# Deeper software pipeline for the table look-up steps: two steps of lead and three slots for the split projections and one-hot rows

A Trainium2 kernel in raw Bass, reviewed for correctness before it was run.

## The reference

~~~python
import numpy as np
import jax
import jax.numpy as jnp
def _softmax(x, axis=-1):
    return jax.nn.softmax(x, axis=axis)
def _gelu(x):
    return jax.nn.gelu(x, approximate=True)
def _silu(x):
    return jax.nn.silu(x)
def _sigmoid(x):
    return jax.nn.sigmoid(x)
def _layernorm(x, axis=-1, eps=1e-05):
    m = jnp.mean(x, axis=axis, keepdims=True)
    v = jnp.var(x, axis=axis, keepdims=True)
    return (x - m) / jnp.sqrt(v + eps)
def _scatter_add(tgt, idx, src, axis=0):
    return tgt.at[idx].add(src)
def _segment_sum(src, seg, n):
    return jax.ops.segment_sum(src, seg, n)
kernel_name = 'mk_rec_standalone_d1_rec_r8_263416'
def setup_inputs(seed: int=0):
    np.random.seed(seed)
    _w = jnp.asarray
    def _rec_inputs():
        import jax
        import jax.numpy as jnp
        _rk = jax.random.key(seed)
        r_dense_x = -0.00338568 + 1.0005 * jax.random.normal(jax.random.fold_in(_rk, 1), (2048, 13), jnp.float32)
        r_sparse_x = jnp.stack([jax.random.randint(jax.random.fold_in(jax.random.fold_in(_rk, 2), 0), (2048,), 2, 12500, jnp.int32), jax.random.randint(jax.random.fold_in(jax.random.fold_in(_rk, 2), 1), (2048,), 1, 99999, jnp.int32), jax.random.randint(jax.random.fold_in(jax.random.fold_in(_rk, 2), 2), (2048,), 0, 12500, jnp.int32), jax.random.randint(jax.random.fold_in(jax.random.fold_in(_rk, 2), 3), (2048,), 5, 12500, jnp.int32), jax.random.randint(jax.random.fold_in(jax.random.fold_in(_rk, 2), 4), (2048,), 20, 99993, jnp.int32), jax.random.randint(jax.random.fold_in(jax.random.fold_in(_rk, 2), 5), (2048,), 0, 99993, jnp.int32), jax.random.randint(jax.random.fold_in(jax.random.fold_in(_rk, 2), 6), (2048,), 2, 99999, jnp.int32), jax.random.randint(jax.random.fold_in(jax.random.fold_in(_rk, 2), 7), (2048,), 2, 99995, jnp.int32), jax.random.randint(jax.random.fold_in(jax.random.fold_in(_rk, 2), 8), (2048,), 0, 99999, jnp.int32), jax.random.randint(jax.random.fold_in(jax.random.fold_in(_rk, 2), 9), (2048,), 2, 99986, jnp.int32), jax.random.randint(jax.random.fold_in(jax.random.fold_in(_rk, 2), 10), (2048,), 4, 99999, jnp.int32), jax.random.randint(jax.random.fold_in(jax.random.fold_in(_rk, 2), 11), (2048,), 15, 99999, jnp.int32), jax.random.randint(jax.random.fold_in(jax.random.fold_in(_rk, 2), 12), (2048,), 0, 99989, jnp.int32), jax.random.randint(jax.random.fold_in(jax.random.fold_in(_rk, 2), 13), (2048,), 5, 99990, jnp.int32), jax.random.randint(jax.random.fold_in(jax.random.fold_in(_rk, 2), 14), (2048,), 2, 99996, jnp.int32), jax.random.randint(jax.random.fold_in(jax.random.fold_in(_rk, 2), 15), (2048,), 3, 99994, jnp.int32), jax.random.randint(jax.random.fold_in(jax.random.fold_in(_rk, 2), 16), (2048,), 0, 99998, jnp.int32), jax.random.randint(jax.random.fold_in(jax.random.fold_in(_rk, 2), 17), (2048,), 13, 99998, jnp.int32), jax.random.randint(jax.random.fold_in(jax.random.fold_in(_rk, 2), 18), (2048,), 10, 12498, jnp.int32), jax.random.randint(jax.random.fold_in(jax.random.fold_in(_rk, 2), 19), (2048,), 0, 99999, jnp.int32), jax.random.randint(jax.random.fold_in(jax.random.fold_in(_rk, 2), 20), (2048,), 0, 99995, jnp.int32), jax.random.randint(jax.random.fold_in(jax.random.fold_in(_rk, 2), 21), (2048,), 1, 99998, jnp.int32), jax.random.randint(jax.random.fold_in(jax.random.fold_in(_rk, 2), 22), (2048,), 1, 99997, jnp.int32), jax.random.randint(jax.random.fold_in(jax.random.fold_in(_rk, 2), 23), (2048,), 2, 99989, jnp.int32), jax.random.randint(jax.random.fold_in(jax.random.fold_in(_rk, 2), 24), (2048,), 6, 12500, jnp.int32), jax.random.randint(jax.random.fold_in(jax.random.fold_in(_rk, 2), 25), (2048,), 2, 99995, jnp.int32)], axis=1)
        return (r_dense_x, r_sparse_x)
    r_dense_x, r_sparse_x = _rec_inputs()
    def _L0_rec_setup():
        import jax, jax.numpy as jnp
        import numpy as np
        B, F, D, DENSE, CARD = (2048, 26, 64, 13, 12500)
        H_BOT, H_TOP = (8, 16)
        key = jax.random.key(seed)
        ks = jax.random.split(key, 12)
        dense_x = jax.random.normal(ks[0], (B, DENSE), dtype=jnp.float32)
        sparse_x = jax.random.randint(ks[1], (B, F), 0, CARD, dtype=jnp.int64)
        tables = jax.random.normal(ks[2], (F, CARD, D), dtype=jnp.float32) * 0.01
        w1 = jax.random.normal(ks[3], (DENSE, H_BOT), dtype=jnp.float32) * (1.0 / np.sqrt(DENSE))
        b1 = jnp.zeros((H_BOT,), dtype=jnp.float32)
        w2 = jax.random.normal(ks[4], (H_BOT, D), dtype=jnp.float32) * (1.0 / np.sqrt(H_BOT))
        b2 = jnp.zeros((D,), dtype=jnp.float32)
        top_in = F * D + D
        tw1 = jax.random.normal(ks[5], (top_in, H_TOP), dtype=jnp.float32) * (1.0 / np.sqrt(top_in))
        tb1 = jnp.zeros((H_TOP,), dtype=jnp.float32)
        tw2 = jax.random.normal(ks[6], (H_TOP, 1), dtype=jnp.float32) * (1.0 / np.sqrt(H_TOP))
        tb2 = jnp.zeros((1,), dtype=jnp.float32)
        return {'dense_x': dense_x, 'sparse_x': sparse_x, 'tables': tables, 'w1': w1, 'b1': b1, 'w2': w2, 'b2': b2, 'tw1': tw1, 'tb1': tb1, 'tw2': tw2, 'tb2': tb2}
    _L0_rec_all = _L0_rec_setup()
    _L0_rec_in = {k: v for k, v in _L0_rec_all.items() if k in ('tables', 'w1', 'b1', 'w2', 'b2', 'tw1', 'tb1', 'tw2', 'tb2')}
    del _L0_rec_all
    return {'r_dense_x': r_dense_x, 'r_sparse_x': r_sparse_x, 'L0_rec_tables': _L0_rec_in['tables'], 'L0_rec_w1': _L0_rec_in['w1'], 'L0_rec_b1': _L0_rec_in['b1'], 'L0_rec_w2': _L0_rec_in['w2'], 'L0_rec_b2': _L0_rec_in['b2'], 'L0_rec_tw1': _L0_rec_in['tw1'], 'L0_rec_tb1': _L0_rec_in['tb1'], 'L0_rec_tw2': _L0_rec_in['tw2'], 'L0_rec_tb2': _L0_rec_in['tb2']}
def reference(r_dense_x, r_sparse_x, L0_rec_tables, L0_rec_w1, L0_rec_b1, L0_rec_w2, L0_rec_b2, L0_rec_tw1, L0_rec_tb1, L0_rec_tw2, L0_rec_tb2):
    import jax
    import jax.numpy as jnp
    def _L0_rec_ref(dense_x, sparse_x, tables, w1, b1, w2, b2, tw1, tb1, tw2, tb2):
        import jax, jax.numpy as jnp
        import numpy as np
        B, F, D, DENSE, CARD = (2048, 26, 64, 13, 12500)
        H_BOT, H_TOP = (8, 16)
        dense_out = jnp.maximum(dense_x @ w1 + b1, 0.0) @ w2 + b2
        emb = jax.vmap(lambda t, idx: t[idx], in_axes=(0, 1), out_axes=1)(tables, sparse_x)
        interaction = jnp.concatenate([emb.reshape(emb.shape[0], -1), dense_out], axis=1)
        logits = jnp.maximum(interaction @ tw1 + tb1, 0.0) @ tw2 + tb2
        return jax.nn.sigmoid(logits)
    y = _L0_rec_ref(r_dense_x, r_sparse_x, L0_rec_tables, L0_rec_w1, L0_rec_b1, L0_rec_w2, L0_rec_b2, L0_rec_tw1, L0_rec_tb1, L0_rec_tw2, L0_rec_tb2)
    return y
_drawn_inputs = setup_inputs
def setup_inputs(seed=0):
    import zlib
    import numpy as np
    out = dict(_drawn_inputs(seed))
    spreads = {'L0_rec_b1': (0.0, 0.8), 'L0_rec_b2': (0.0, 2.0), 'L0_rec_tb1': (0.0, 0.271)}
    factors = {'r_dense_x': 3.165, 'L0_rec_tables': 28.457, 'L0_rec_w1': 2.884, 'L0_rec_w2': 3.049}
    for name, (base, spread) in spreads.items():
        noise = np.random.default_rng([zlib.crc32(name.encode()), seed]).standard_normal(out[name].shape)
        drawn = base * np.exp(spread * noise) if base else spread * noise
        out[name] = jnp.asarray(drawn.astype(out[name].dtype))
    for name, factor in factors.items():
        out[name] = (out[name] * factor).astype(out[name].dtype)
    return out
~~~

## The kernel before

This version passed the check below.

~~~python
import concourse.bass as bass
from concourse import mybir
from contextlib import ExitStack
def embedding_mlp_kernel(nc, dense_x, sparse_x, tables, w1, b1, w2, b2, tw1, tb1, tw2, tb2, out):
    f32, bf16, i32, u32 = mybir.dt.float32, mybir.dt.bfloat16, mybir.dt.int32, mybir.dt.uint32
    ALU = mybir.AluOpType
    ACT = mybir.ActivationFunctionType
    AX = mybir.AxisListType
    P = 128
    B, DENSE = dense_x.shape
    F, CARD, D = tables.shape
    H_BOT, H_TOP = w1.shape[1], tw1.shape[1]
    TILES = B // P
    BANK = 512
    BANKS = B // BANK
    PER_BANK = BANK // P
    DMA = 16
    LOOKED_UP = 6
    GATHERED = F - LOOKED_UP
    CHUNKS = GATHERED * D // P
    RING = 2 * CHUNKS
    ALL_CHUNKS = TILES * CHUNKS
    RUN = 4
    BLOCK = RUN * P
    BLOCKS = CARD // BLOCK
    REST = (CARD - BLOCKS * BLOCK) // RUN
    H = P // H_TOP
    GROUP_BLOCKS = H // RUN
    GROUP_ROWS = GROUP_BLOCKS * BLOCK
    GROUPS = -(-CARD // GROUP_ROWS)
    PAIRS = RUN * D // P
    STEPS = LOOKED_UP * GROUPS
    SPLITS = 3
    DIGITS = 3
    LO, G1, HH = range(DIGITS)
    assert GROUP_ROWS == 1024 and BLOCK == 512 and REST * RUN + BLOCKS * BLOCK == CARD
    def extent(g):
        blocks = min(GROUP_BLOCKS, BLOCKS + 1 - g * GROUP_BLOCKS)
        return (REST if g * GROUP_BLOCKS + blocks > BLOCKS else P), blocks
    def place(j):
        s, i = divmod(j, GROUPS)
        return s, {GROUPS - 1: GROUPS - 2, GROUPS - 2: GROUPS - 1}.get(i, i), i
    sparse_v = sparse_x.rearrange("(p t) f -> p (t f)", t=TILES)
    dense_v = dense_x.rearrange("(p t) k -> p (t k)", t=TILES)
    rows_v = tables.rearrange("f c d -> (f c) d")
    out_v = out.rearrange("(p t) o -> p (t o)", t=TILES)
    digits_dram = nc.dram_tensor("digits_dram", [LOOKED_UP, DIGITS * B], bf16, kind="Internal").ap()
    ctx = ExitStack()
    with ctx:
        def sb(name, shape, dt=f32):
            return ctx.enter_context(nc.sbuf_tensor(name, shape, dt))
        def pb(name):
            return ctx.enter_context(nc.psum_tensor(name, [P, BANK], f32))
        def sem(name):
            return ctx.enter_context(nc.semaphore(name))
        sparse_sb = sb("sparse_sb", [P, TILES * F], i32)
        dense_sb = sb("dense_sb", [P, TILES * DENSE])
        w1_sb = sb("w1_sb", [DENSE, H_BOT])
        b1_sb = sb("b1_sb", [H_BOT, 1])
        w2_sb = sb("w2_sb", [H_BOT, D])
        b2_sb = sb("b2_sb", [D, 1])
        tw1_emb = sb("tw1_emb", [P, CHUNKS, H_TOP])
        tw1_dense = sb("tw1_dense", [D, H_TOP])
        tw1_pair = sb("tw1_pair", [P, LOOKED_UP, 2 * H_TOP])
        tb1_row = sb("tb1_row", [1, TILES, H_TOP])
        tw2_all = sb("tw2_all", [P, TILES, H_TOP])
        tb2_sb = sb("tb2_sb", [P, 1])
        identity = sb("identity", [P, P])
        ones_row = sb("ones_row", [1, P])
        field_base = sb("field_base", [P, TILES, F])
        partition = sb("partition", [P, 1], i32)
        partition_f = sb("partition_f", [P, 1])
        part_h = sb("part_h", [P, 1], i32)
        part_unit = sb("part_unit", [P, 1], i32)
        part_h_f = sb("part_h_f", [P, 1])
        part_unit_f = sb("part_unit_f", [P, 1])
        unit = sb("unit", [P, H_TOP])
        add_h = sb("add_h", [P, H_TOP])
        wrap = sb("wrap", [P, TILES * F])
        wrapped = sb("wrapped", [P, TILES * F])
        row_index = sb("row_index", [P, TILES * F], i32)
        local = sb("local", [P, TILES, LOOKED_UP], i32)
        digit_i = sb("digit_i", [P, 4, TILES, LOOKED_UP], i32)
        digit_f = sb("digit_f", [P, TILES, DIGITS, LOOKED_UP])
        digit_rows = sb("digit_rows", [DIGITS * LOOKED_UP, B], bf16)
        digit_bc = sb("digit_bc", [P, 2, DIGITS * B], bf16)
        xT = sb("xT", [DENSE, BANK])
        bottomT = sb("bottomT", [H_BOT, BANK])
        dense_outT = sb("dense_outT", [D, B])
        emb = sb("emb", [P, RING, P])
        embT = sb("embT", [P, 2, P])
        table = sb("table", [P, 2, BLOCKS + 1, RUN * D])
        tableT = sb("tableT", [P, BANK])
        residual = sb("residual", [P, P])
        parts = sb("parts", [P, 2, SPLITS, P], bf16)
        key = sb("key", [P, 2, B], bf16)
        onehot = sb("onehot", [P, 2, B], bf16)
        picked = sb("picked", [P, B])
        weighted = sb("weighted", [P, TILES, H_TOP])
        logits = sb("logits", [P, TILES])
        result = sb("result", [P, TILES])
        hidden_ps = pb("hidden_ps")
        looked_ps = [pb(f"looked_ps{q}") for q in range(BANKS)]
        tableT_ps = pb("tableT_ps")
        embT_ps = pb("embT_ps")
        projected_ps = pb("projected_ps")
        sparse_loaded = sem("sparse_loaded")
        dense_loaded = sem("dense_loaded")
        bottom_weights = sem("bottom_weights")
        top_weights = sem("top_weights")
        head_weights = sem("head_weights")
        pair_zeroed = sem("pair_zeroed")
        base_ready = sem("base_ready")
        identity_zeroed = sem("identity_zeroed")
        identity_ready = sem("identity_ready")
        constants = sem("constants")
        dve_step = sem("dve_step")
        index_ready = sem("index_ready")
        digits_ready = sem("digits_ready")
        digits_in_psum = sem("digits_in_psum")
        digit_rows_ready = sem("digit_rows_ready")
        digits_stored = sem("digits_stored")
        digits_loaded = [sem(f"digits_loaded{k}") for k in range(2)]
        table_loaded = [sem(f"table_loaded{k}") for k in range(2)]
        bottom_in_psum = sem("bottom_in_psum")
        bottom_ready = sem("bottom_ready")
        gathered = [sem(f"gathered{r}") for r in range(RING)]
        emb_transposed = sem("emb_transposed")
        embT_ready = sem("embT_ready")
        table_transposed = sem("table_transposed")
        tableT_ready = sem("tableT_ready")
        projected = sem("projected")
        high_ready = sem("high_ready")
        residual_ready = sem("residual_ready")
        middle_ready = sem("middle_ready")
        parts_ready = sem("parts_ready")
        key_ready = sem("key_ready")
        onehot_ready = sem("onehot_ready")
        step_done = sem("step_done")
        picked_ready = sem("picked_ready")
        picked_added = sem("picked_added")
        hidden_ready = sem("hidden_ready")
        logits_ready = sem("logits_ready")
        result_ready = sem("result_ready")
        stored = sem("stored")
        TABLE_LOADS = 2
        BOTTOM_STAGES = 3
        def fill(sem_value):
            return sem_value * DMA
        block = ctx.enter_context(nc.Block())
        @block.sync
        def _(sp):
            def load_table(s):
                rows = tables[GATHERED + s]
                sp.dma_start(table[:, s % 2, 0:BLOCKS, :],
                             rows[0:BLOCKS * BLOCK, :].rearrange("(q p r) d -> p q (r d)", p=P, r=RUN))\
                  .then_inc(table_loaded[s % 2], DMA)
                sp.dma_start(table[0:REST, s % 2, BLOCKS, :],
                             rows[BLOCKS * BLOCK:CARD, :].rearrange("(p r) d -> p (r d)", r=RUN))\
                  .then_inc(table_loaded[s % 2], DMA)
            def load_digits(s):
                sp.dma_start(digit_bc[:, s % 2, :], digits_dram[s:s + 1, :].to_broadcast([P, DIGITS * B]))\
                  .then_inc(digits_loaded[s % 2], DMA)
            sp.dma_start(sparse_sb[:, :], sparse_v).then_inc(sparse_loaded, DMA)
            sp.dma_start(dense_sb[:, :], dense_v).then_inc(dense_loaded, DMA)
            load_table(0)
            sp.wait_ge(digit_rows_ready, BANKS)
            sp.dma_start(digits_dram.rearrange("s (g b) -> g s b", g=DIGITS), digit_rows[:, :])\
              .then_inc(digits_stored, DMA)
            sp.wait_ge(digits_stored, DMA)
            load_digits(0)
            load_table(1)
            load_digits(1)
            for s in range(2, LOOKED_UP):
                sp.wait_ge(table_transposed, (s - 1) * GROUPS)
                load_table(s)
                sp.wait_ge(picked_ready, (s - 1) * BANKS)
                load_digits(s)
            sp.wait_ge(result_ready, 1)
            sp.dma_start(out_v, result[:, :]).then_inc(stored, DMA)
            sp.wait_ge(stored, DMA)
        @block.gpsimd
        def _(pool):
            pool.iota(field_base[:, :, :], [[0, TILES], [CARD, F]], base=0, channel_multiplier=0,
                      allow_small_or_imprecise_dtypes=True).then_inc(base_ready, 1)
            pool.memset(identity[:, :], 0.0).then_inc(identity_zeroed, 1)
            pool.wait_ge(identity_zeroed, 1)
            pool.affine_select(out=identity[:, :], in_=identity[:, :], compare_op=ALU.not_equal, fill=1.0,
                               base=0, pattern=[[-1, P]], channel_multiplier=1).then_inc(identity_ready, 1)
            pool.iota(partition[:, :], [[0, 1]], base=0, channel_multiplier=1).then_inc(constants, 1)
            pool.iota(unit[:, :], [[1, H_TOP]], base=0, channel_multiplier=0,
                      allow_small_or_imprecise_dtypes=True).then_inc(constants, 1)
            for n in range(ALL_CHUNKS):
                tile, c = divmod(n, CHUNKS)
                if n < 2 * CHUNKS and c == 0:
                    pool.wait_ge(index_ready, tile + 1)
                if n >= RING:
                    pool.wait_ge(emb_transposed, n - RING + 1)
                for e in range(P // D):
                    f = c * (P // D) + e
                    pool.indirect_dma_start(
                        out=emb[:, n % RING, e * D:(e + 1) * D], out_offset=None, in_=rows_v,
                        in_offset=bass.IndirectOffsetOnAxis(
                            ap=row_index[:, tile * F + f:tile * F + f + 1].bitcast(u32), axis=0),
                    ).then_inc(gathered[n % RING], DMA)
        @block.scalar
        def _(act):
            act.dma_start(w1_sb[:, :], w1).then_inc(bottom_weights, DMA)
            act.dma_start(b1_sb[:, :], b1.rearrange("(h o) -> h o", o=1)).then_inc(bottom_weights, DMA)
            act.dma_start(w2_sb[:, :], w2).then_inc(bottom_weights, DMA)
            act.dma_start(b2_sb[:, :], b2.rearrange("(h o) -> h o", o=1)).then_inc(bottom_weights, DMA)
            act.dma_start(tw1_dense[:, :], tw1[F * D:F * D + D, :]).then_inc(top_weights, DMA)
            act.dma_start(tb1_row[:, :, :], tb1.rearrange("(o t h) -> o t h", o=1, t=1)
                          .to_broadcast([1, TILES, H_TOP])).then_inc(top_weights, DMA)
            act.dma_start(tw1_emb[:, :, :], tw1[0:GATHERED * D, :].rearrange("(c p) h -> p c h", p=P))\
               .then_inc(top_weights, DMA)
            act.wait_ge(pair_zeroed, 1)
            for e in range(2):
                act.dma_start(tw1_pair[e * D:(e + 1) * D, :, e * H_TOP:(e + 1) * H_TOP],
                              tw1[GATHERED * D:F * D, :].rearrange("(s d) h -> d s h", d=D))\
                   .then_inc(top_weights, DMA)
            act.dma_start(tw2_all[:, :, :], tw2.rearrange("(p t h) o -> p t (h o)", p=1, t=1)
                          .to_broadcast([P, TILES, H_TOP])).then_inc(head_weights, DMA)
            act.dma_start(tb2_sb[:, :], tb2.rearrange("(p o) -> p o", p=1).to_broadcast([P, 1]))\
               .then_inc(head_weights, DMA)
            for q in range(BANKS):
                act.wait_ge(digits_in_psum, q + 1)
                act.activation(digit_rows[:, q * BANK:(q + 1) * BANK], looked_ps[q][0:DIGITS * LOOKED_UP, :],
                               ACT.Copy).then_inc(digit_rows_ready, 1)
            def table_steps(j):
                act.wait_ge(table_transposed, j + 1)
                act.activation(tableT[:, :], tableT_ps[:, :], ACT.Copy).then_inc(tableT_ready, 1)
            def high(j):
                act.wait_ge(projected, j + 1)
                if j >= 2:
                    act.wait_ge(step_done, j - 1)
                act.activation(parts[:, j % 2, 0, :], projected_ps[:, (j % 2) * P:(j % 2 + 1) * P], ACT.Copy)\
                   .then_inc(high_ready, 1)
            def middle(j):
                act.wait_ge(residual_ready, j + 1)
                act.activation(parts[:, j % 2, 1, :], residual[:, :], ACT.Copy).then_inc(middle_ready, 1)
            def chunk(n):
                act.wait_ge(emb_transposed, n + 1)
                act.activation(embT[:, n % 2, :], embT_ps[:, (n % 2) * P:(n % 2 + 1) * P], ACT.Copy)\
                   .then_inc(embT_ready, 1)
            table_steps(0)
            high(0)
            middle(0)
            for j in range(STEPS):
                if j + 1 < STEPS:
                    table_steps(j + 1)
                chunk(2 * j)
                if j + 1 < STEPS:
                    high(j + 1)
                chunk(2 * j + 1)
                if j + 1 < STEPS:
                    middle(j + 1)
            for n in range(2 * STEPS, ALL_CHUNKS):
                chunk(n)
            act.wait_ge(head_weights, fill(2))
            act.wait_ge(logits_ready, 1)
            act.activation(result[:, :], logits[:, :], ACT.Sigmoid, bias=tb2_sb[:, 0:1]).then_inc(result_ready, 1)
        @block.vector
        def _(dve):
            done = [0]
            def link(instruction):
                done[0] += 1
                instruction.then_inc(dve_step, 1)
                dve.wait_ge(dve_step, done[0])
            dve.memset(tw1_pair[:, :, :], 0.0).then_inc(pair_zeroed, 1)
            dve.wait_ge(sparse_loaded, DMA)
            dve.wait_ge(base_ready, 1)
            base = field_base[:, :, :].rearrange("p t f -> p (t f)")
            for a, b in ((0, F), (F, TILES * F)):
                link(dve.tensor_scalar(wrap[:, a:b], sparse_sb[:, a:b], 0.0, float(CARD), ALU.is_lt, ALU.mult))
                link(dve.scalar_tensor_tensor(wrapped[:, a:b], sparse_sb[:, a:b], float(-CARD), wrap[:, a:b],
                                              ALU.max, ALU.add))
                dve.scalar_tensor_tensor(row_index[:, a:b], wrapped[:, a:b], float(CARD - 1), base[:, a:b],
                                         ALU.min, ALU.add).then_inc(index_ready, 1)
            link(dve.tensor_scalar(local[:, :, :],
                                   wrapped[:, :].rearrange("p (t f) -> p t f", f=F)[:, :, GATHERED:F],
                                   float(CARD - 1), None, ALU.min))
            g_i, lo_i, h1_i, h0_i = (digit_i[:, k, :, :] for k in range(4))
            link(dve.tensor_scalar(g_i, local[:, :, :], 10, None, ALU.logical_shift_right))
            link(dve.tensor_scalar(lo_i, local[:, :, :], 2, P - 1, ALU.logical_shift_right, ALU.bitwise_and))
            link(dve.tensor_scalar(h1_i, local[:, :, :], 7, RUN, ALU.logical_shift_right, ALU.bitwise_and))
            link(dve.tensor_scalar(h0_i, local[:, :, :], RUN - 1, None, ALU.bitwise_and))
            dve.tensor_scalar(digit_f[:, :, G1, :], g_i, 1.0, None, ALU.add).then_inc(digits_ready, 1)
            dve.tensor_copy(digit_f[:, :, LO, :], lo_i).then_inc(digits_ready, 1)
            dve.tensor_tensor(digit_f[:, :, HH, :], h1_i, h0_i, ALU.add).then_inc(digits_ready, 1)
            dve.wait_ge(constants, 2)
            link(dve.tensor_copy(partition_f[:, :], partition[:, :]))
            link(dve.tensor_scalar(part_h[:, :], partition[:, :], 4, None, ALU.logical_shift_right))
            link(dve.tensor_scalar(part_unit[:, :], partition[:, :], H_TOP - 1, None, ALU.bitwise_and))
            link(dve.tensor_copy(part_h_f[:, :], part_h[:, :]))
            link(dve.tensor_copy(part_unit_f[:, :], part_unit[:, :]))
            link(dve.tensor_scalar(add_h[:, :], unit[:, :], part_unit_f[:, 0:1], None, ALU.is_equal))
            link(dve.memset(ones_row[:, :], 1.0))
            dve.wait_ge(bottom_weights, fill(4))
            for q in range(BANKS):
                cols = slice(q * BANK, (q + 1) * BANK)
                dve.wait_ge(bottom_in_psum, q * BOTTOM_STAGES + 1)
                dve.tensor_copy(xT[:, :], tableT_ps[0:DENSE, :]).then_inc(bottom_ready, 1)
                dve.wait_ge(bottom_in_psum, q * BOTTOM_STAGES + 2)
                dve.tensor_scalar(bottomT[:, :], tableT_ps[0:H_BOT, :], b1_sb[:, 0:1], 0.0, ALU.add, ALU.max)\
                   .then_inc(bottom_ready, 1)
                dve.wait_ge(bottom_in_psum, q * BOTTOM_STAGES + 3)
                dve.tensor_scalar(dense_outT[:, cols], tableT_ps[0:D, :], b2_sb[:, 0:1], None, ALU.add)\
                   .then_inc(bottom_ready, 1)
            def make_key(s):
                dve.wait_ge(digits_loaded[s % 2], fill(s // 2 + 1))
                bc = digit_bc[:, s % 2, :].rearrange("p (g b) -> p g b", g=DIGITS)
                dve.scalar_tensor_tensor(key[:, s % 2, :], bc[:, LO, :], partition_f[:, 0:1], bc[:, G1, :],
                                         ALU.is_equal, ALU.mult).then_inc(key_ready, 1)
            def make_onehot(j):
                s, g, i = place(j)
                if i == 0:
                    make_key(s)
                    dve.wait_ge(key_ready, s + 1)
                if j >= 2:
                    dve.wait_ge(step_done, j - 1)
                dve.tensor_scalar(onehot[:, j % 2, :], key[:, s % 2, :], float(g + 1), None, ALU.is_equal)\
                   .then_inc(onehot_ready, 1)
            def split(j):
                dve.wait_ge(high_ready, j + 1)
                dve.tensor_tensor(residual[:, :], projected_ps[:, (j % 2) * P:(j % 2 + 1) * P],
                                  parts[:, j % 2, 0, :], ALU.subtract).then_inc(residual_ready, 1)
                dve.wait_ge(middle_ready, j + 1)
                dve.tensor_tensor(parts[:, j % 2, 2, :], residual[:, :], parts[:, j % 2, 1, :], ALU.subtract)\
                   .then_inc(parts_ready, 1)
            def pick(s):
                h = digit_bc[:, s % 2, HH * B:(HH + 1) * B]
                dve.wait_ge(step_done, (s + 1) * GROUPS)
                if s >= 1:
                    dve.wait_ge(picked_added, s)
                for q in range(BANKS):
                    cols = slice(q * BANK, (q + 1) * BANK)
                    dve.scalar_tensor_tensor(picked[:, cols], h[:, cols], part_h_f[:, 0:1], looked_ps[q][:, :],
                                             ALU.is_equal, ALU.mult).then_inc(picked_ready, 1)
            make_onehot(0)
            split(0)
            for j in range(STEPS):
                if j + 1 < STEPS:
                    make_onehot(j + 1)
                    split(j + 1)
                if (j + 1) % GROUPS == 0:
                    pick(j // GROUPS)
            dve.wait_ge(head_weights, fill(2))
            dve.wait_ge(hidden_ready, 1)
            link(dve.scalar_tensor_tensor(weighted[:, :, :],
                                          hidden_ps[:, 0:TILES * H_TOP].rearrange("p (t h) -> p t h", h=H_TOP),
                                          0.0, tw2_all[:, :, :], ALU.max, ALU.mult))
            dve.tensor_reduce(logits[:, :], weighted[:, :, :], AX.X, ALU.add).then_inc(logits_ready, 1)
        @block.tensor
        def _(pe):
            def hidden(tile):
                return hidden_ps[:, tile * H_TOP:(tile + 1) * H_TOP]
            pe.wait_ge(identity_ready, 1)
            pe.wait_ge(digits_ready, DIGITS)
            for q in range(BANKS):
                for k in range(PER_BANK):
                    last = pe.transpose(looked_ps[q][0:DIGITS * LOOKED_UP, k * P:(k + 1) * P],
                                        digit_f[:, q * PER_BANK + k, :, :].rearrange("p g s -> p (g s)"),
                                        identity[:, :])
                last.then_inc(digits_in_psum, 1)
            pe.wait_ge(dense_loaded, DMA)
            pe.wait_ge(bottom_weights, fill(4))
            for q in range(BANKS):
                if q:
                    pe.wait_ge(bottom_ready, q * BOTTOM_STAGES)
                for k in range(PER_BANK):
                    t = q * PER_BANK + k
                    last = pe.transpose(tableT_ps[0:DENSE, k * P:(k + 1) * P],
                                        dense_sb[:, t * DENSE:(t + 1) * DENSE], identity[:, :])
                last.then_inc(bottom_in_psum, 1)
                pe.wait_ge(bottom_ready, q * BOTTOM_STAGES + 1)
                pe.matmul(tableT_ps[0:H_BOT, :], w1_sb[:, :], xT[:, :], start=True, stop=True)\
                  .then_inc(bottom_in_psum, 1)
                pe.wait_ge(bottom_ready, q * BOTTOM_STAGES + 2)
                pe.matmul(tableT_ps[0:D, :], w2_sb[:, :], bottomT[:, :], start=True, stop=True)\
                  .then_inc(bottom_in_psum, 1)
            pe.wait_ge(bottom_ready, BANKS * BOTTOM_STAGES)
            pe.wait_ge(top_weights, fill(5))
            pe.matmul(hidden_ps[:, 0:TILES * H_TOP], ones_row[:, :], tb1_row[:, :, :].rearrange("o t h -> o (t h)"),
                      start=True, stop=False)
            for t in range(TILES):
                pe.matmul(hidden(t), dense_outT[:, t * P:(t + 1) * P], tw1_dense[:, :], start=False, stop=False)
            def transpose_table(j):
                s, g, i = place(j)
                rows, blocks = extent(g)
                if i == 0:
                    pe.wait_ge(table_loaded[s % 2], fill(TABLE_LOADS * (s // 2 + 1)))
                if j:
                    pe.wait_ge(tableT_ready, j)
                for q in range(blocks):
                    for w in range(PAIRS):
                        k = q * PAIRS + w
                        last = pe.transpose(tableT_ps[:, k * P:k * P + rows],
                                            table[0:rows, s % 2, g * GROUP_BLOCKS + q, w * P:(w + 1) * P],
                                            identity[0:rows, 0:rows])
                last.then_inc(table_transposed, 1)
            def project(j):
                s, g, i = place(j)
                rows, blocks = extent(g)
                pe.wait_ge(tableT_ready, j + 1)
                if j >= 2:
                    pe.wait_ge(residual_ready, j - 1)
                for k in range(blocks * PAIRS):
                    at = (j % 2) * P + k * 2 * H_TOP
                    last = pe.matmul(projected_ps[0:rows, at:at + 2 * H_TOP], tableT[:, k * P:k * P + rows],
                                     tw1_pair[:, s, :], start=True, stop=True)
                last.then_inc(projected, 1)
            def look_up(j, part):
                s, g, i = place(j)
                rows, blocks = extent(g)
                cols = blocks * RUN * H_TOP
                if part == 0:
                    pe.wait_ge(onehot_ready, j + 1)
                    pe.wait_ge(parts_ready, j + 1)
                for q in range(BANKS):
                    if part == 0 and i == 0 and s:
                        pe.wait_ge(picked_ready, (s - 1) * BANKS + q + 1)
                    last = pe.matmul(looked_ps[q][0:cols, :], parts[0:rows, j % 2, part, 0:cols],
                                     onehot[0:rows, j % 2, q * BANK:(q + 1) * BANK],
                                     start=i == 0 and part == 0, stop=i == GROUPS - 1 and part == SPLITS - 1)
                if part == SPLITS - 1:
                    last.then_inc(step_done, 1)
            def add_picked(s):
                pe.wait_ge(picked_ready, (s + 1) * BANKS)
                for t in range(TILES):
                    last = pe.matmul(hidden(t), picked[:, t * P:(t + 1) * P], add_h[:, :], start=False, stop=False)
                last.then_inc(picked_added, 1)
            def transpose_chunk(n):
                pe.wait_ge(gathered[n % RING], fill(P // D * (n // RING + 1)))
                if n >= 2:
                    pe.wait_ge(embT_ready, n - 1)
                pe.transpose(embT_ps[:, (n % 2) * P:(n % 2 + 1) * P], emb[:, n % RING, :], identity[:, :])\
                  .then_inc(emb_transposed, 1)
            def add_chunk(n):
                tile, c = divmod(n, CHUNKS)
                pe.wait_ge(embT_ready, n + 1)
                last = pe.matmul(hidden(tile), embT[:, n % 2, :], tw1_emb[:, c, :], start=False,
                                 stop=n == ALL_CHUNKS - 1)
                if n == ALL_CHUNKS - 1:
                    last.then_inc(hidden_ready, 1)
            transpose_table(0)
            project(0)
            for j in range(STEPS):
                if j + 1 < STEPS:
                    transpose_table(j + 1)
                transpose_chunk(2 * j)
                look_up(j, 0)
                if j and j % GROUPS == 0:
                    add_picked(j // GROUPS - 1)
                if j + 1 < STEPS:
                    project(j + 1)
                add_chunk(2 * j)
                transpose_chunk(2 * j + 1)
                look_up(j, 1)
                add_chunk(2 * j + 1)
                look_up(j, 2)
            for n in range(2 * STEPS, ALL_CHUNKS):
                transpose_chunk(n)
                if n == 2 * STEPS:
                    add_picked(LOOKED_UP - 1)
                add_chunk(n)
_INS = ["r_dense_x", "r_sparse_x"] + ["L0_rec_" + n for n in
        ("tables", "w1", "b1", "w2", "b2", "tw1", "tb1", "tw2", "tb2")]
def kernel(**inputs):
    import numpy as _np
    import concourse.bacc as _bacc
    from concourse import mybir as _mybir
    from concourse.bass_utils import run_bass_kernel_spmd as _run
    nc = _bacc.Bacc("TRN2", target_bir_lowering=False, num_devices=1)
    arrays, args = {}, []
    for name in _INS:
        a = _np.ascontiguousarray(inputs[name])
        arrays[f"in_{name}"] = a
        args.append(nc.dram_tensor(f"in_{name}", a.shape, _mybir.dt.from_np(a.dtype), kind="ExternalInput").ap())
    out_shape = (inputs["r_dense_x"].shape[0], inputs["L0_rec_tw2"].shape[1])
    out = nc.dram_tensor("out", out_shape, _mybir.dt.float32, kind="ExternalOutput").ap()
    embedding_mlp_kernel(nc, *args, out)
    r = _run(nc, [arrays], core_ids=[0])
    return r.results[0]["out"]
~~~

## The change

The look-up of the last six fields runs as 78 steps of transpose, project, split and one-hot matmul. The change starts the preparation of a step two steps ahead of its use instead of one, so that the tensor engine waits less for the scalar and vector engines. `parts` and `onehot` grow from two slots to `SLOTS = LEAD + 1 = 3`, and their reuse waits become `step_done >= j - SLOTS + 1`. The prologue and the loops of all three engines move by `LEAD`, while the PSUM buffers keep their layout.

~~~diff
--- before.py
+++ after.py
@@ -30,8 +30,10 @@
     GROUPS = -(-CARD // GROUP_ROWS)
     PAIRS = RUN * D // P
     STEPS = LOOKED_UP * GROUPS
     SPLITS = 3
+    LEAD = 2
+    SLOTS = LEAD + 1
     DIGITS = 3
     LO, G1, HH = range(DIGITS)
     assert GROUP_ROWS == 1024 and BLOCK == 512 and REST * RUN + BLOCKS * BLOCK == CARD
     def extent(g):
@@ -91,11 +93,11 @@
         embT = sb("embT", [P, 2, P])
         table = sb("table", [P, 2, BLOCKS + 1, RUN * D])
         tableT = sb("tableT", [P, BANK])
         residual = sb("residual", [P, P])
-        parts = sb("parts", [P, 2, SPLITS, P], bf16)
+        parts = sb("parts", [P, SLOTS, SPLITS, P], bf16)
         key = sb("key", [P, 2, B], bf16)
-        onehot = sb("onehot", [P, 2, B], bf16)
+        onehot = sb("onehot", [P, SLOTS, B], bf16)
         picked = sb("picked", [P, B])
         weighted = sb("weighted", [P, TILES, H_TOP])
         logits = sb("logits", [P, TILES])
         result = sb("result", [P, TILES])
@@ -231,31 +233,32 @@
                 act.wait_ge(table_transposed, j + 1)
                 act.activation(tableT[:, :], tableT_ps[:, :], ACT.Copy).then_inc(tableT_ready, 1)
             def high(j):
                 act.wait_ge(projected, j + 1)
-                if j >= 2:
-                    act.wait_ge(step_done, j - 1)
-                act.activation(parts[:, j % 2, 0, :], projected_ps[:, (j % 2) * P:(j % 2 + 1) * P], ACT.Copy)\
+                if j >= SLOTS:
+                    act.wait_ge(step_done, j - SLOTS + 1)
+                act.activation(parts[:, j % SLOTS, 0, :], projected_ps[:, (j % 2) * P:(j % 2 + 1) * P], ACT.Copy)\
                    .then_inc(high_ready, 1)
             def middle(j):
                 act.wait_ge(residual_ready, j + 1)
-                act.activation(parts[:, j % 2, 1, :], residual[:, :], ACT.Copy).then_inc(middle_ready, 1)
+                act.activation(parts[:, j % SLOTS, 1, :], residual[:, :], ACT.Copy).then_inc(middle_ready, 1)
             def chunk(n):
                 act.wait_ge(emb_transposed, n + 1)
                 act.activation(embT[:, n % 2, :], embT_ps[:, (n % 2) * P:(n % 2 + 1) * P], ACT.Copy)\
                    .then_inc(embT_ready, 1)
-            table_steps(0)
-            high(0)
-            middle(0)
+            for j in range(LEAD):
+                table_steps(j)
+                high(j)
+                middle(j)
             for j in range(STEPS):
-                if j + 1 < STEPS:
-                    table_steps(j + 1)
+                if j + LEAD < STEPS:
+                    table_steps(j + LEAD)
                 chunk(2 * j)
-                if j + 1 < STEPS:
-                    high(j + 1)
+                if j + LEAD < STEPS:
+                    high(j + LEAD)
                 chunk(2 * j + 1)
-                if j + 1 < STEPS:
-                    middle(j + 1)
+                if j + LEAD < STEPS:
+                    middle(j + LEAD)
             for n in range(2 * STEPS, ALL_CHUNKS):
                 chunk(n)
             act.wait_ge(head_weights, fill(2))
             act.wait_ge(logits_ready, 1)
@@ -316,18 +319,18 @@
                 s, g, i = place(j)
                 if i == 0:
                     make_key(s)
                     dve.wait_ge(key_ready, s + 1)
-                if j >= 2:
-                    dve.wait_ge(step_done, j - 1)
-                dve.tensor_scalar(onehot[:, j % 2, :], key[:, s % 2, :], float(g + 1), None, ALU.is_equal)\
+                if j >= SLOTS:
+                    dve.wait_ge(step_done, j - SLOTS + 1)
+                dve.tensor_scalar(onehot[:, j % SLOTS, :], key[:, s % 2, :], float(g + 1), None, ALU.is_equal)\
                    .then_inc(onehot_ready, 1)
             def split(j):
                 dve.wait_ge(high_ready, j + 1)
                 dve.tensor_tensor(residual[:, :], projected_ps[:, (j % 2) * P:(j % 2 + 1) * P],
-                                  parts[:, j % 2, 0, :], ALU.subtract).then_inc(residual_ready, 1)
+                                  parts[:, j % SLOTS, 0, :], ALU.subtract).then_inc(residual_ready, 1)
                 dve.wait_ge(middle_ready, j + 1)
-                dve.tensor_tensor(parts[:, j % 2, 2, :], residual[:, :], parts[:, j % 2, 1, :], ALU.subtract)\
+                dve.tensor_tensor(parts[:, j % SLOTS, 2, :], residual[:, :], parts[:, j % SLOTS, 1, :], ALU.subtract)\
                    .then_inc(parts_ready, 1)
             def pick(s):
                 h = digit_bc[:, s % 2, HH * B:(HH + 1) * B]
                 dve.wait_ge(step_done, (s + 1) * GROUPS)
@@ -336,14 +339,15 @@
                 for q in range(BANKS):
                     cols = slice(q * BANK, (q + 1) * BANK)
                     dve.scalar_tensor_tensor(picked[:, cols], h[:, cols], part_h_f[:, 0:1], looked_ps[q][:, :],
                                              ALU.is_equal, ALU.mult).then_inc(picked_ready, 1)
-            make_onehot(0)
-            split(0)
+            for j in range(LEAD):
+                make_onehot(j)
+                split(j)
             for j in range(STEPS):
-                if j + 1 < STEPS:
-                    make_onehot(j + 1)
-                    split(j + 1)
+                if j + LEAD < STEPS:
+                    make_onehot(j + LEAD)
+                    split(j + LEAD)
                 if (j + 1) % GROUPS == 0:
                     pick(j // GROUPS)
             dve.wait_ge(head_weights, fill(2))
             dve.wait_ge(hidden_ready, 1)
@@ -419,10 +423,10 @@
                     pe.wait_ge(parts_ready, j + 1)
                 for q in range(BANKS):
                     if part == 0 and i == 0 and s:
                         pe.wait_ge(picked_ready, (s - 1) * BANKS + q + 1)
-                    last = pe.matmul(looked_ps[q][0:cols, :], parts[0:rows, j % 2, part, 0:cols],
-                                     onehot[0:rows, j % 2, q * BANK:(q + 1) * BANK],
+                    last = pe.matmul(looked_ps[q][0:cols, :], parts[0:rows, j % SLOTS, part, 0:cols],
+                                     onehot[0:rows, j % SLOTS, q * BANK:(q + 1) * BANK],
                                      start=i == 0 and part == 0, stop=i == GROUPS - 1 and part == SPLITS - 1)
                 if part == SPLITS - 1:
                     last.then_inc(step_done, 1)
             def add_picked(s):
@@ -442,19 +446,20 @@
                 last = pe.matmul(hidden(tile), embT[:, n % 2, :], tw1_emb[:, c, :], start=False,
                                  stop=n == ALL_CHUNKS - 1)
                 if n == ALL_CHUNKS - 1:
                     last.then_inc(hidden_ready, 1)
-            transpose_table(0)
-            project(0)
+            for j in range(LEAD):
+                transpose_table(j)
+                project(j)
             for j in range(STEPS):
-                if j + 1 < STEPS:
-                    transpose_table(j + 1)
+                if j + LEAD < STEPS:
+                    transpose_table(j + LEAD)
                 transpose_chunk(2 * j)
                 look_up(j, 0)
                 if j and j % GROUPS == 0:
                     add_picked(j // GROUPS - 1)
-                if j + 1 < STEPS:
-                    project(j + 1)
+                if j + LEAD < STEPS:
+                    project(j + LEAD)
                 add_chunk(2 * j)
                 transpose_chunk(2 * j + 1)
                 look_up(j, 1)
                 add_chunk(2 * j + 1)
~~~

## The check

The check is the build for the chip, then a run in the instruction-level simulator with its race detector on. The run must end, and the outputs must be finite and agree with the reference within bounds. The ways it can end:

A. it passes
B. a data race: two accesses to the same memory (SBUF, PSUM or DRAM) that nothing orders, a PSUM bank conflict among them
C. a semaphore race: a wait that different increments can meet, or an increment or clear that is not ordered with a wait and can change what the wait sees
D. deadlock or hang: instructions wait on each other for ever, whether the build finds the cycle, the simulator stops, or the run times out
E. NaN or inf turns up in an output or on the way
F. wrong values: finite, but they differ from the reference by more than the check allows
G. a read of memory that was never written or still holds another tile's data, or an access out of bounds
H. the build refuses the kernel: no space, an operand or instruction that the hardware rules do not allow, or a check of the builder such as low-precision accumulation
I. the chip stops the program with an error

## The review, before the run

Sizes: GROUPS is 13, STEPS is 78, BANKS is 4, CHUNKS is 10 and ALL_CHUNKS is 160.

**`projected_ps` (least trust).** It still has two slots (`j % 2`), and both lie in one PSUM bank. In trip j, PE now runs `project(j + 2)` while slot `(j + 1) % 2` belongs to step j+1. The explicit wait `pe.wait_ge(residual_ready, j - 1)` proves only that `residual(j)` is done. `look_up(j, 0)` proves only `split(j)`. Neither keeps PE off the bank while `high(j+1)` or the residual subtraction of j+1 reads it. In the old version `look_up(j, 0)` gave that order.

The order now comes from `pe.wait_ge(tableT_ready, j + 1)`, which is j+3 for step j+2. ACT issues `table_steps(j+2)` after `middle(j+1)`. `middle(j+1)` waits for `residual_ready >= j+2`, and that subtraction waited for `high_ready >= j+2`. So both reads of step j+1 are complete before `project(j+2)` writes. In the prologue, `table_steps(1)` follows `middle(0)`, so `project(1)` is covered as well. ACT and DVE reads of the bank are also serial, because `high(j+1)` follows `middle(j)`.

**`parts` and `onehot`.** `high(j)` and `make_onehot(j)` wait for `step_done >= j-2`, so steps 0 to j-3 are finished. Step j-3 is the previous user of slot `j % 3`. Steps 0 to 2 use fresh slots. `middle` and the third split part follow `high` of the same step through semaphores. All writers and the reader in `look_up` use `j % SLOTS`.

**`tableT_ps` and `tableT`.** `transpose_table(j)` waits for `tableT_ready >= j`, so the previous copy is finished. On PE the order stays transpose(0), project(0), transpose(1), project(1) and so on. Hence `table_transposed >= j+1` implies `project(j-1)` has read `tableT`.

**`residual`.** `split(j)` waits for `middle_ready >= j+1` before DVE can reach the next subtraction.

**`embT` and `embT_ps`.** The order transpose, add, transpose, add is unchanged.

**`key`, `digit_bc` and `table`.** `make_key(s+1)` now runs in DVE trip 13s+11, before `pick(s)`. It writes the other key slot, whose last reader was an earlier DVE instruction. It needs `load_digits(s+1)`, which needs `pick(s-1)`; that ran in trip 13s-1. `pick(s)` reads HH from slot s%2, and `load_digits(s+2)` waits for that pick. `load_table(s)` waits for `table_transposed >= 13(s-1)`, meaning all of table s-2. Each load semaphore has its earlier count consumed before a new load is issued on it.

**Deadlock at a field boundary.** `pick(s)` sits after `split(13s+14)`. That split needs `project(13s+14)` from PE trip 13s+12, plus `step_done >= 13s+12`. PE trip 13s+12 needs nothing from `pick(s)`, so `step_done` reaches 13s+13 and the pick proceeds. PE trip 13s+13 then waits for it in `look_up` and in `add_picked(s)`. `picked_added >= s` was given in PE trip 13s. In ordinary trips, ACT `high(j+2)` needs PE trip j-1 finished and the projection of trip j. PE reaches that projection after the transposes that `table_steps(j+2)` and `chunk(2j)` need. No cycle appears.

**Loop ends.** The prologue does steps 0 and 1 on all three engines, and the guards `j + LEAD < STEPS` stop at 77. Each engine makes 78 increments. `pick(5)` falls in trip 77, and `add_picked(5)` comes at chunk 156.

**Uninitialised reads.** The partial group (53 rows, 64 columns) comes at i = 11. Both `projected_ps` slots are fully written by steps 0 and 1, so the full-width `high` copy reads initialised data. The first and last step of each field are full.

**Space and rules.** `parts` adds 768 bytes and `onehot` 4096 bytes per partition. The total is near 152 KiB, below the roughly 208 KiB the Trainium skill gives as usable in its SBUF page. PSUM stays at eight banks, and no new kind of instruction or semaphore appears.

**Numerics.** The three-way bf16 split and the accumulation order are unchanged.

Chances: A 92%, B 4%, C 1%, D 1%, E 0.3%, F 0.7%, G 0.5%, H 0.4%, I 0.1%.

Forecast: A

## The result

The version failed with a data race.

~~~text
RaceCondition: Single-core race (core 0)
WRITE(residual) without proper synchronization with prior op READ(residual) which is DVE instruction #38, but this WRITE is only synchronized with DVE instructions through #37.
Prior Instruction I-2161 : DVE TensorTensor wait:S[middle_ready]>=1 out=[dt.bfloat16@parts_set+256:[[1152, 128], [1, 128]]] in=[dt.float32@residual_set:[[128, 128], [1, 128]], dt.bfloat16@parts_set+128:[[1152, 128], [1, 128]]] op=AluOpType.subtract  update:S[parts_ready]++1
Current Instruction I-2164 : DVE TensorTensor wait:S[high_ready]>=2 out=[dt.float32@residual_set:[[128, 128], [1, 128]]] in=[dt.float32@projected_ps_set+128:[[512, 128], [1, 128]], dt.bfloat16@parts_set+384:[[1152, 128], [1, 128]]] op=AluOpType.subtract  update:S[residual_ready]++1
~~~

## The repair

A later version passed the same check. Against the failing version:

~~~diff
--- before.py
+++ after.py
@@ -93,7 +93,7 @@
         embT = sb("embT", [P, 2, P])
         table = sb("table", [P, 2, BLOCKS + 1, RUN * D])
         tableT = sb("tableT", [P, BANK])
-        residual = sb("residual", [P, P])
+        residual = sb("residual", [P, SLOTS, P])
         parts = sb("parts", [P, SLOTS, SPLITS, P], bf16)
         key = sb("key", [P, 2, B], bf16)
         onehot = sb("onehot", [P, SLOTS, B], bf16)
@@ -240,7 +240,7 @@
                    .then_inc(high_ready, 1)
             def middle(j):
                 act.wait_ge(residual_ready, j + 1)
-                act.activation(parts[:, j % SLOTS, 1, :], residual[:, :], ACT.Copy).then_inc(middle_ready, 1)
+                act.activation(parts[:, j % SLOTS, 1, :], residual[:, j % SLOTS, :], ACT.Copy).then_inc(middle_ready, 1)
             def chunk(n):
                 act.wait_ge(emb_transposed, n + 1)
                 act.activation(embT[:, n % 2, :], embT_ps[:, (n % 2) * P:(n % 2 + 1) * P], ACT.Copy)\
@@ -326,10 +326,10 @@
                    .then_inc(onehot_ready, 1)
             def split(j):
                 dve.wait_ge(high_ready, j + 1)
-                dve.tensor_tensor(residual[:, :], projected_ps[:, (j % 2) * P:(j % 2 + 1) * P],
+                dve.tensor_tensor(residual[:, j % SLOTS, :], projected_ps[:, (j % 2) * P:(j % 2 + 1) * P],
                                   parts[:, j % SLOTS, 0, :], ALU.subtract).then_inc(residual_ready, 1)
                 dve.wait_ge(middle_ready, j + 1)
-                dve.tensor_tensor(parts[:, j % SLOTS, 2, :], residual[:, :], parts[:, j % SLOTS, 1, :], ALU.subtract)\
+                dve.tensor_tensor(parts[:, j % SLOTS, 2, :], residual[:, j % SLOTS, :], parts[:, j % SLOTS, 1, :], ALU.subtract)\
                    .then_inc(parts_ready, 1)
             def pick(s):
                 h = digit_bc[:, s % 2, HH * B:(HH + 1) * B]
~~~

## Which parts matter

Each of these was run through the same check:

- only the part of the repair at lines 96 to 96 (from `residual = sb("residual", [P, P])`) of the failing version: was refused by the build ("AssertionError: activation free size mismatch: AP[0] has 128 elements per partition, AP[1] has 384 elements per partition /   line 487, in kernel: embedding_mlp_kernel(nc, *args, out) /   line 208, in embedding_mlp_kernel: @block.scalar")
- only the part of the repair at lines 243 to 243 (from `act.activation(parts[:, j % SLOTS, 1, :], residual[:, :], ACT.Copy).th`) of the failing version: was refused by the build ("IndexError: too many indices for AP: access pattern is 2-dimensional, but 3 were indexed /   line 487, in kernel: embedding_mlp_kernel(nc, *args, out) /   line 208, in embedding_mlp_kernel: @block.scalar")
- only the part of the repair at lines 329 to 332 (from `dve.tensor_tensor(residual[:, :], projected_ps[:, (j % 2) * P:(j % 2 +`) of the failing version: was refused by the build ("IndexError: too many indices for AP: access pattern is 2-dimensional, but 3 were indexed /   line 487, in kernel: embedding_mlp_kernel(nc, *args, out) /   line 266, in embedding_mlp_kernel: @block.vector")
- the repair without its part at lines 96 to 96 (from `residual = sb("residual", [P, P])`) of the failing version: was refused by the build ("IndexError: too many indices for AP: access pattern is 2-dimensional, but 3 were indexed /   line 487, in kernel: embedding_mlp_kernel(nc, *args, out) /   line 208, in embedding_mlp_kernel: @block.scalar")
- the repair without its part at lines 243 to 243 (from `act.activation(parts[:, j % SLOTS, 1, :], residual[:, :], ACT.Copy).th`) of the failing version: was refused by the build ("AssertionError: activation free size mismatch: AP[0] has 128 elements per partition, AP[1] has 384 elements per partition /   line 487, in kernel: embedding_mlp_kernel(nc, *args, out) /   line 208, in embedding_mlp_kernel: @block.scalar")
- the repair without its part at lines 329 to 332 (from `dve.tensor_tensor(residual[:, :], projected_ps[:, (j % 2) * P:(j % 2 +`) of the failing version: was refused by the build ("AssertionError: tensor_tensor free size mismatch: AP[0] has 384 elements per partition, AP[1] has 128 elements per partition /   line 487, in kernel: embedding_mlp_kernel(nc, *args, out) /   line 266, in embedding_mlp_kernel: @block.vector")

## Why

The fault is a write after read on the single buffer `residual = sb("residual", [P, P])`, both accesses by the vector engine. `split(j)` writes `residual` in its first subtraction. ACT reads it in `middle(j)`, and the second subtraction reads it again. `dve.wait_ge(middle_ready, j + 1)` stands before that second read, so it proves that ACT has finished, not that the second read has. The increment on that read's own instruction is `parts_ready`, and only PE waits on it, in `look_up(j, 0)`.

The tool's operands fix the trips. The prior instruction waits for `middle_ready` >= 1 and writes `parts_set+256`, slot 0, part 2: the second subtraction of `split(0)`. The current one waits for `high_ready` >= 2 and reads `projected_ps_set+128` and `parts_set+384`, slot 1 of each: the first subtraction of `split(1)`.

The instruction numbers agree. DVE issues 1 memset, 6 index operations, 1 for `local`, 4 digit extractions, 3 digit conversions, 7 constants and 12 for the bottom layer, which makes 34. `make_key(0)` is 35, the first one-hot 36, and the two subtractions of `split(0)` are 37 and 38. `make_onehot(1)` is 39, and the write that was refused is 40.

Before the change, `split(1)` waited for `high(1)`, which waited for `project(1)`. On PE that stood after `look_up(0, 0)`, which had waited for `parts_ready` >= 1. The second read of `split(0)` was therefore ordered by way of PE.

With `LEAD = 2`, `project(1)` is in the prologue, ahead of every `look_up`. The remaining path runs through ACT: `high(1)` follows `middle(0)`, which waited for `residual_ready` >= 1. That signal comes from instruction 37, hence "only synchronized with DVE instructions through #37".

The steady state has the same gap. `project(j + 2)` follows `look_up(j, 0)`, so it vouches for `split(j)`, while the reader to be ordered is `split(j + 1)`. Except at `i == 0`, where DVE waits for `key_ready`, `make_onehot` gives no help: its `step_done` wait reaches back three steps.

The repair gives `residual` three slots, indexed `j % SLOTS`. The previous user of a slot is then `split(j - 3)`. `split(j)` waits for `high(j)`, which for j >= 3 waits for `step_done` >= j - 2. That implies `look_up(j - 3)` is finished, and with it the `parts_ready` of `split(j - 3)`. This is a real cure in the checker's terms: the conflicting accesses now use different memory, and each reuse has a semaphore chain behind it.

The partial runs were all refused by the build for shape or index errors. They show only that the allocation, the ACT line and the DVE lines must change together. The repair touched no line that does not name `residual`, and the repaired version passed. So the check passes with the two-slot `projected_ps`, the single `tableT`, the slots of `parts` and `onehot`, and the loop bounds as the change left them.

Two alternatives look sufficient, both not run. Two slots would be ordered by `look_up(j - 2, 0)` standing before `project(j)`. Keeping one buffer and adding `dve.wait_ge(parts_ready, j)` before the first subtraction for j >= 1 would close the gap directly. The evidence does not settle whether either passes or which is fastest.

## On a chip

No harm on the chip is shown. The Trainium skill's VectorE page measures stale data for a same-engine read after write and says one intervening DVE op removes it; this is a write after read, with `make_onehot` always between the two, and no page measures that case. It may be that only the checker objects, but nothing shown promises that the order is safe.

## The review in hindsight

The step that went wrong is "`split(j)` waits for `middle_ready >= j+1` before DVE can reach the next subtraction." It closes the ACT reader and stops. It does not list the second reader, `dve.tensor_tensor(parts[:, j % SLOTS, 2, :], residual[:, :], ...)`, which is issued after that wait, and in effect it takes DVE program order as enough.

The kernel itself argued against that assumption: `link` follows an instruction with `dve.wait_ge(dve_step, done[0])`, and `make_key` is followed by `dve.wait_ge(key_ready, s + 1)`, all on one engine.

The review had the key in hand. Under `projected_ps` it noted that `look_up(j, 0)` now proves only `split(j)` and that "In the old version `look_up(j, 0)` gave that order." Asking which other buffers relied on the same edge, and following `parts_ready` from `split(0)` to `split(1)`, would have found that `project(1)` now precedes every wait on it.

The `key` line leans on the same assumption ("an earlier DVE instruction"), though there `onehot_ready`, `step_done`, `picked_ready` and `digits_loaded` do close the order.

## What to carry to other kernels

When a pipeline's lead grows, list every buffer that keeps its old slot count and find the semaphore chain that ordered its reuse; a chain through another engine may now vouch for one step too few. List all readers of the buffer, including the writer's own engine: a wait placed before a read says nothing about that read's completion. In this hand-synchronised kernel, the race detector wanted a semaphore path even between two instructions of the vector engine.
